# A change to a kernel

A Trainium2 kernel in Tile. Each change is traced through the code before it is run; then its result is given, and at the end why.

## The inputs

From the reference program:

~~~python
kernel_name = 'mk_adj_resnorm_d1_adj_256_054488'
def setup_inputs(seed: int = 0):
    np.random.seed(seed)
    _w = jnp.asarray
    def _rec_inputs():
        import jax
        import jax.numpy as jnp
        _gk = jax.random.key(seed)
        x = -7.109e-05 + 0.9999 * jax.random.normal(jax.random.fold_in(_gk, 1), (8, 2048, 256), jnp.float32)
        _a = jax.random.bernoulli(jax.random.fold_in(_gk, 2), 0.00390625, (2048, 2048))
        _a = jnp.logical_or(_a, jnp.swapaxes(_a, -1, -2))
        _a = jnp.logical_or(_a, jnp.eye(2048, dtype=bool))
        adj = _a.astype(jnp.int32)
        return x, adj
    x, adj = _rec_inputs()
    def _L0_gnn_setup():
        import jax, jax.numpy as jnp
        import numpy as np
        EPS = 1e-05
        def _layernorm(x, g, b):
            mu = jnp.mean(x, axis=-1, keepdims=True)
            var = jnp.mean(jnp.square(x - mu), axis=-1, keepdims=True)
            return (x - mu) * jax.lax.rsqrt(var + EPS) * g + b
        key = jax.random.key(seed)
        ks = jax.random.split(key, 8)
        F, N, C, H = (4096, 64, 256, 8)
        x = jax.random.normal(ks[0], (F, N, C), dtype=jnp.float32)
        adj = jax.random.randint(ks[1], (N, N), 0, 2, dtype=jnp.int32)
        adj = jnp.maximum(adj, jnp.eye(N, dtype=jnp.int32))
        s = 1.0 / np.sqrt(C)
        w_qkv = jax.random.normal(ks[2], (C, 3 * C), dtype=jnp.float32) * s
        w1 = jax.random.normal(ks[3], (C, C), dtype=jnp.float32) * s
        b1 = jnp.zeros((C,), dtype=jnp.float32)
        w2 = jax.random.normal(ks[4], (C, C), dtype=jnp.float32) * s
        b2 = jnp.zeros((C,), dtype=jnp.float32)
        ln1_g = jnp.ones((C,), jnp.float32)
        ln1_b = jnp.zeros((C,), jnp.float32)
        ln2_g = jnp.ones((C,), jnp.float32)
        ln2_b = jnp.zeros((C,), jnp.float32)
        return {'x': x, 'adj': adj, 'w_qkv': w_qkv, 'ln1_g': ln1_g, 'ln1_b': ln1_b, 'ln2_g': ln2_g, 'ln2_b': ln2_b, 'w1': w1, 'b1': b1, 'w2': w2, 'b2': b2}
    _L0_gnn_all = _L0_gnn_setup()
    _L0_gnn_in = {k: v for k, v in _L0_gnn_all.items() if k in ('w_qkv', 'ln1_g', 'ln1_b', 'ln2_g', 'ln2_b', 'w1', 'b1', 'w2', 'b2', )}
    del _L0_gnn_all
    return {
        "x": x,
        "adj": adj,
        "L0_gnn_w_qkv": _L0_gnn_in["w_qkv"],
        "L0_gnn_ln1_g": _L0_gnn_in["ln1_g"],
        "L0_gnn_ln1_b": _L0_gnn_in["ln1_b"],
        "L0_gnn_ln2_g": _L0_gnn_in["ln2_g"],
        "L0_gnn_ln2_b": _L0_gnn_in["ln2_b"],
        "L0_gnn_w1": _L0_gnn_in["w1"],
        "L0_gnn_b1": _L0_gnn_in["b1"],
        "L0_gnn_w2": _L0_gnn_in["w2"],
        "L0_gnn_b2": _L0_gnn_in["b2"],
    }
~~~

## The kernel

This version passes the check below.

~~~python
import math
from collections import deque
from contextlib import ExitStack
import concourse.bass as bass
import concourse.tile as tile
from concourse import mybir
from concourse._compat import with_exitstack
from concourse.masks import make_identity
F32 = mybir.dt.float32
BF16 = mybir.dt.bfloat16
I32 = mybir.dt.int32
I8 = mybir.dt.int8
F8 = mybir.dt.float8e5
AF = mybir.ActivationFunctionType
ALU = mybir.AluOpType
AX = mybir.AxisListType
P = 128
H = 8
D = 32
CH = 512
EPS = 1e-5
SUM_MIN = 1e-25
SUM_MAX = 1e19
BANK, MORE, WAIT, TURNED, ROOM, INPUTS = -1, -2, -3, -4, -5, -10
STEP, UNIT, TURN, KEPT = 2200, 1024, 1400, 2200
MASKED = -57344.0
CODE = -5.0
BIG = 2.0 ** 64
LOWEST = -3.0e38
def stats(nc, small, t, mhalf):
    st = small.tile([P, nc.vector.BN_STATS_DIM], F32, name="st")
    nc.vector.bn_stats(st, t)
    mv = small.tile([P, nc.vector.BN_AGGR_DIM], F32, name="mv")
    nc.vector.bn_aggr(mv, st)
    rs = small.tile([P, 1], F32, name="rs")
    nc.gpsimd.tensor_scalar(rs, mv[:, 1:2], EPS, 1.0, op0=ALU.add, op1=ALU.mult)
    nc.gpsimd.tensor_tensor(rs, rs, mhalf, ALU.pow)
    return mv, rs
def in_columns(nc, out, lhsT, rhs, start, stop):
    for r in range(0, P, D):
        nc.tensor.matmul(out[r:r + D], lhsT[:, r:r + D], rhs, start=start, stop=stop)
def normalize(nc, dst, t, mv, rs):
    nc.vector.tensor_scalar(dst, t, mv[:, 0:1], rs, op0=ALU.subtract, op1=ALU.mult)
@with_exitstack
def fast_path(ctx, tc, cst, x, adj, out, RS):
    nc = tc.nc
    F, N, C = x.shape
    NCK, TPC, MB = N // CH, CH // P, N // P
    LD = 3
    dp = ctx.enter_context(tc.tile_pool(name="dp", bufs=1, space=bass.MemoryType.DRAM))
    mkp = ctx.enter_context(tc.tile_pool(name="mkp", bufs=MB // 2 + 1))
    ld = ctx.enter_context(tc.tile_pool(name="ld", bufs=LD))
    kp = ctx.enter_context(tc.tile_pool(name="kp", bufs=3 * NCK - 2))
    qp = ctx.enter_context(tc.tile_pool(name="qp", bufs=4))
    vp = ctx.enter_context(tc.tile_pool(name="vp", bufs=3 * NCK - 2))
    pp = ctx.enter_context(tc.tile_pool(name="pp", bufs=12))
    work = ctx.enter_context(tc.tile_pool(name="work", bufs=1))
    yp = ctx.enter_context(tc.tile_pool(name="yp", bufs=3))
    op = ctx.enter_context(tc.tile_pool(name="op", bufs=1))
    small = ctx.enter_context(tc.tile_pool(name="small", bufs=4))
    ps_s = [ctx.enter_context(tc.tile_pool(name=f"ps_s{i}", bufs=1, space=bass.MemoryType.PSUM)) for i in range(3)]
    ps_x = [ctx.enter_context(tc.tile_pool(name=f"ps_x{i}", bufs=1, space=bass.MemoryType.PSUM)) for i in range(2)]
    ctx.enter_context(tc.manual_schedule())
    ident, identb, wqkv, w1s, w2s = cst["ident"], cst["identb"], cst["wqkv"], cst["w1s"], cst["w2s"]
    state = {"pair": 0, "side": None, "turn": 0, "turned": False, "holder": None, "tails": 0, "credit": 0}
    def columns(out, lhsT, rhs, start, stop):
        state["credit"] -= 4 * out.shape[-1]
        in_columns(nc, out, lhsT, rhs, start, stop)
    def transposes(ps, src, ident=ident):
        state["credit"] -= TURN
        for j, s in enumerate(src):
            nc.tensor.transpose(ps[:, j * P:(j + 1) * P], s, ident)
    def score_pair():
        i = state["pair"]
        state["pair"] = (i + 1) % 3
        return ps_s[i].tile([P, 2, CH], F32, name=f"s{i}")
    def bank(dt=F32):
        shape = [P, CH] if dt == F32 else [P, 2, CH]
        if state["side"] is not None:
            i = 1 - state["side"]
            return ps_x[i].tile(shape, dt, name=f"x{i}")
        i = state["turn"]
        state["turn"] = (i + 1) % 5
        pool = ps_s[i] if i < 3 else ps_x[i - 3]
        return pool.tile(shape, dt, name=f"s{i}" if i < 3 else f"x{i - 3}")
    live = [None] * LD
    def take(shape, dt):
        live.pop(0)
        live.append(ld.tile(shape, dt, name="in"))
        return live[-1]
    def give(t):
        live[:] = [None if u is t else u for u in live]
    MD = dp.tile([NCK, MB // 2, P, 2 * CH // 4], I32, name="md")
    MK = {}
    def words(mask):
        return mask.rearrange("p b q -> p (b q)").bitcast(I32)
    def mask_piece(t, qc, k):
        MK[t, qc, k] = mkp.tile([P, 2, CH], F8, name="mask")
        return MK[t, qc, k]
    def mask_blocks(qc, mc, cv, to=None):
        for half in range(2):
            yield BANK
            ps = bank(BF16)
            for r in range(2):
                for j in range(TPC):
                    rr = 2 * half + r
                    nc.tensor.transpose(ps[:, r, j * P:(j + 1) * P], cv[:, j, rr * P:(rr + 1) * P], identb)
            k = 2 * mc + half
            m = to[half] if to else mask_piece(0, qc, k)
            if half:
                nc.vector.tensor_tensor(m, ps, cst["ones"][:, 0:1, None].to_broadcast([P, 2, CH]), ALU.min, saturate=False)
            else:
                nc.scalar.copy(m.bitcast(I8), ps)
            nc.sync.dma_start(MD[qc, k], words(m))
    def load_mask(f, qc, k):
        nc.sync.dma_start(words(mask_piece(f, qc, k)), MD[qc, k])
    QT, KT, V, XT = {}, {}, {}, {}
    XD = [dp.tile([NCK, P, 2, CH], F32, name=f"xd{f}") for f in range(F)]
    def queries(f, c, xT):
        for g in range(2):
            yield from channels(QT, qp, "qT", (f, c, g), xT, g * P)
    def turn_rows(xc, xT):
        for a in range(2):
            yield BANK
            ps = bank()
            transposes(ps, [xc[:, j, a * P:(a + 1) * P] for j in range(TPC)])
            nc.scalar.copy(xT[:, a, :], ps)
    def turn(f, c):
        yield INPUTS - 2
        xc, xT = take([P, TPC, C], F32), take([P, 2, CH], F32)
        nc.sync.dma_start(xc, x[f, c * CH:(c + 1) * CH, :].rearrange("(j p) c -> p j c", p=P))
        yield 5
        yield from turn_rows(xc, xT)
        give(xc)
        yield 1
        nc.sync.dma_start(XD[f][c], xT)
        XT[f, c] = xT
        give(xT)
    def channels(store, pool, name, key, xT, k0):
        yield BANK
        ps = bank()
        for a in range(2):
            if a:
                yield MORE
            columns(ps, wqkv[:, a, k0:k0 + P], xT[:, a, :], start=(a == 0), stop=(a == 1))
        store[key] = pool.tile([P, CH], F32, name=name)
        nc.scalar.copy(store[key], ps)
    def reload(f, c):
        while (f, c) not in XT:
            yield 1
        yield INPUTS - 1
        xT = take([P, 2, CH], F32)
        nc.sync.dma_start(xT, XD[f][c])
        yield 5
        return xT
    def project(f, c, g, xT=None):
        if xT is None:
            xT = yield from reload(f, c)
            while len(KT) < (2 * f + g) * NCK + c:
                yield 1
        yield from channels(KT, kp, "kT", (f, c, g), xT, C + g * P)
        yield BANK
        ps = bank()
        for j in range(TPC):
            if j:
                yield MORE
            for a in range(2):
                columns(ps[:, j * P:(j + 1) * P], xT[:, a, j * P:(j + 1) * P],
                        wqkv[:, a, 2 * C + g * P:2 * C + (g + 1) * P], start=(a == 0), stop=(a == 1))
        v = vp.tile([P, TPC, P], F32, name="v")
        nc.scalar.copy(v, ps.rearrange("p (j c) -> p j c", c=P))
        V[f, c, g] = v
        give(xT)
    PT, O, OT, RC = {}, {}, {}, {}
    def scores(item):
        f, qc, g, mb = item
        pt = PT[item] = pp.tile([P, 4, CH], F32, name="p")
        ps2 = [score_pair() for _ in range(2)]
        for half in (1, 0):
            for j in range(2):
                r = D * (2 * half + j)
                nc.tensor.matmul(ps2[half][:, j, :], KT[f, mb // TPC, g][r:r + D, (mb % TPC) * P:(mb % TPC + 1) * P],
                                 QT[f, qc, g][r:r + D, :], start=True, stop=True)
        for half, ps in enumerate(ps2):
            nc.vector.tensor_tensor(pt[:, 2 * half:2 * half + 2, :], ps,
                                    MK[f, qc, mb // 2][:, mb % 2, None, :].to_broadcast([P, 2, CH]), ALU.add)
    def exponentials(item):
        nc.scalar.activation(PT[item], PT[item], AF.Exp, scale=1.0 / math.sqrt(D))
    LAST = MB - 1
    def values(item):
        f, qc, g, mb = item
        grp = (f, qc, g)
        if mb == 0:
            i = state["side"]
            O[grp] = ps_x[i].tile([P, CH], F32, name=f"x{i}")
        for h in range(4):
            r = D * h
            nc.tensor.matmul(O[grp][r:r + D, :], V[f, mb // TPC, g][:, mb % TPC, r:r + D], PT[item][:, h, :],
                             start=(mb == 0), stop=(mb == LAST))
        if mb == LAST:
            OT[grp] = op.tile([P, CH], F32, name=f"oT{g}")
            nc.scalar.copy(OT[grp], O.pop(grp))
    POOLED = (0, 3, 6, 8, 10, 12, 14)
    MOVED = ((1, 4, 7, 11), (2, 5, 9, 13))
    ALONE = 15
    ENDED = MB - 5
    SUM = 4
    def add_up(item):
        f, qc, g, mb = item
        for chain in MOVED:
            if mb in chain[1:] and not ((f, qc, g) == items[-1][:3] and mb >= ENDED):
                nc.gpsimd.dma_start(PT[f, qc, g, chain[0]], PT.pop(item), accum_op=ALU.add)
        if mb in POOLED[1:] and not ((f, qc, g) == items[-1][:3] and mb >= ENDED):
            first = PT[f, qc, g, POOLED[0]]
            nc.gpsimd.tensor_tensor(first, first, PT.pop(item), ALU.add)
    CALM = (LAST, 0, 1, 2, 3, 4)
    def calm():
        return 1 + (LAST - 1 - state["now"]) % MB if (state["now"] + 1) % MB not in CALM else 1
    def lag():
        return (4, 4, 4, 4, 2, 2, 2, 2, 2, 2, 3, 3, 3, 4, 4, 4)[state["now"] % MB]
    def norm(t, per=1):
        mv = small.tile([P, TPC, nc.vector.BN_AGGR_DIM], F32, name="mv")
        for j in range(TPC):
            st = small.tile([P, nc.vector.BN_STATS_DIM], F32, name="st")
            nc.vector.bn_stats(st, t[:, j, :])
            nc.vector.bn_aggr(mv[:, j, :], st)
            if j % per == per - 1:
                yield 1
        rs = small.tile([P, TPC], F32, name="rs")
        nc.gpsimd.tensor_scalar(rs, mv[:, :, 1], EPS, 1.0, op0=ALU.add, op1=ALU.mult)
        nc.gpsimd.tensor_tensor(rs, rs, cst["mhalf"], ALU.pow)
        nb = small.tile([P, TPC], F32, name="nb")
        nc.gpsimd.tensor_tensor(nb, mv[:, :, 0], rs, ALU.mult)
        nc.gpsimd.tensor_scalar(nb, nb, -1.0, 1.0, op0=ALU.mult, op1=ALU.mult)
        yield lag()
        for j in range(TPC):
            nc.scalar.activation(t[:, j, :], t[:, j, :], AF.Identity, bias=nb[:, j:j + 1], scale=rs[:, j:j + 1])
            if j % per == per - 1:
                yield 1
    def rows(v):
        return v[:, None, :].to_broadcast([P, TPC, C])
    def denominator(f, qc, g, ready):
        grp = (f, qc, g)
        blocks = [ALONE, MOVED[0][0], POOLED[0], MOVED[1][0]]
        late = {2: ready - 1, 3: ready + 1}
        if (f, qc, g) == items[-1][:3]:
            blocks = [POOLED[0], 11, 12, MOVED[0][0], 13, 14, MOVED[1][0], 15]
            late = {n: len(items) - k for n, k in ((2, 2), (3, 1), (4, 1), (5, 0), (6, 0), (7, 0))}
        yield BANK
        ps = bank()
        for n, block in enumerate(blocks):
            if n:
                yield MORE
            while state["now"] < late.get(n, 0):
                yield WAIT
            term = PT.pop((f, qc, g, block))
            state["credit"] -= 4 * CH
            for h in range(4):
                r = D * h
                nc.tensor.matmul(ps[r:r + D, :], cst["ones"], term[:, h, :], start=(n == 0), stop=(n == len(blocks) - 1))
        dT = op.tile([P, CH], F32, name="dT")
        nc.scalar.copy(dT, ps)
        yield 1
        yield BANK
        ps = bank()
        transposes(ps, [dT[:, j::TPC] for j in range(TPC)])
        if g == 0:
            RC[f, qc] = op.tile([P, TPC, H], F32, name="rc")
        rc = RC[f, qc]
        den = ps.rearrange("p (j c) -> p j c", c=P)[:, :, ::D]
        nc.vector.reciprocal(rc[:, :, 4 * g:4 * g + 4], den)
        nc.vector.tensor_tensor(RS[:, 0], RS[:, 0], den, ALU.add)
        nc.vector.tensor_tensor(RS[:, 1], RS[:, 1], den, ALU.min)
        if g == 1:
            begin = items.index((f, qc, g, LAST)) + SUM + 2
            start(begin, outcome(f, qc) if (f, qc) != (F - 1, NCK - 1) else finish(f, qc), begin)
    def outcome(f, qc):
        yield ROOM
        state["tails"] += 1
        xin = x[f, qc * CH:(qc + 1) * CH, :].rearrange("(p j) c -> p j c", p=P)
        y = yp.tile([P, TPC, C], F32, name="y")
        yield from divide(f, qc, y)
        nc.gpsimd.dma_start(y, xin, accum_op=ALU.add)
        begin = items.index((f, qc, 1, LAST)) + SUM + 2
        if (f, qc) == (F - 1, NCK - 2):
            xb = take([P, TPC, C], F32)
            nc.sync.dma_start(xb, xin)
            start(begin + 8, tail(f, qc, y, xin, begin + 11, 2, xb), begin + 11)
        else:
            start(begin + 10, tail(f, qc, y, xin, begin + 33), begin + 27)
    def divide(f, qc, y):
        rc = RC.pop((f, qc))
        for gg in range(2):
            oT = OT.pop((f, qc, gg))
            yield BANK
            ps = bank()
            transposes(ps, [oT[:, j::TPC] for j in range(TPC)])
            nc.vector.tensor_tensor(y[:, :, gg * P:(gg + 1) * P].rearrange("p j (h d) -> p j h d", d=D),
                                    ps.rearrange("p (j h d) -> p j h d", h=4, d=D),
                                    rc[:, :, 4 * gg:4 * gg + 4, None].to_broadcast([P, TPC, 4, D]), ALU.mult)
    def tail(f, qc, y, xin, due, per=1, xb=None):
        yield from norm(y, per)
        second = yield from feed_forward(y, xb is not None)
        start(state["now"] + 1, closing(f, qc, y, second, xin, per, xb), due)
    def closing(f, qc, y, second, xin, per, xb):
        yield from second
        yield 1
        z = y
        yield from norm(z, per)
        if xb is None:
            yield calm()
            nc.gpsimd.tensor_tensor(z, z, rows(cst["g2r"]), ALU.mult)
            nc.gpsimd.tensor_tensor(z, z, rows(cst["be2r"]), ALU.add)
            yield 1
            nc.gpsimd.dma_start(z, xin, accum_op=ALU.add)
            yield 7
        else:
            nc.gpsimd.tensor_tensor(z, z, rows(cst["g2r"]), ALU.mult)
            nc.gpsimd.tensor_tensor(z, z, xb, ALU.add)
            yield 2
        yield from norm(z, per if xb is None else TPC)
        nc.sync.dma_start(out[f, qc * CH:(qc + 1) * CH, :].rearrange("(p j) c -> p j c", p=P), z)
        state["tails"] -= 1
    def half_stats(t):
        mv = small.tile([P, 2, nc.vector.BN_AGGR_DIM], F32, name="mv")
        for j in range(2):
            st = small.tile([P, nc.vector.BN_STATS_DIM], F32, name="st")
            nc.vector.bn_stats(st, t[:, j, :])
            nc.vector.bn_aggr(mv[:, j, :], st)
        rs = small.tile([P, 2], F32, name="rs")
        nc.gpsimd.tensor_scalar(rs, mv[:, :, 1], EPS, 1.0, op0=ALU.add, op1=ALU.mult)
        nc.gpsimd.tensor_tensor(rs, rs, cst["mhalf"][:, 0:2], ALU.pow)
        return mv, rs
    def half_norm(t, mv, rs):
        nb = small.tile([P, 2], F32, name="nb")
        nc.vector.scalar_tensor_tensor(nb, mv[:, :, 0], -1.0, rs, op0=ALU.mult, op1=ALU.mult)
        for j in range(2):
            nc.scalar.activation(t[:, j, :], t[:, j, :], AF.Identity, bias=nb[:, j:j + 1], scale=rs[:, j:j + 1])
    def half_rows(h, y, xr, xb, yT, hT, dst):
        own = slice(2 * h, 2 * h + 2)
        q = slice(2 * h * P, 2 * (h + 1) * P)
        y, xr, xb = y[:, own], xr[:, own], xb[:, own]
        def row2(v):
            return v[:, None, :].to_broadcast([P, 2, C])
        nc.vector.tensor_tensor(y, y, xr, ALU.add)
        if h:
            yield
        found = half_stats(y)
        yield
        half_norm(y, *found)
        nc.gpsimd.tensor_tensor(xr, y, row2(cst["g1r"]), ALU.mult)
        nc.gpsimd.tensor_tensor(xr, xr, row2(cst["be1b2r"]), ALU.add)
        yield
        ps = bank()
        transposes(ps, [y[:, j, a * P:(a + 1) * P] for a in range(2) for j in range(2)])
        for a in range(2):
            nc.scalar.activation(yT[:, a, q], ps[:, a * 2 * P:(a + 1) * 2 * P], AF.Identity,
                                 bias=cst["be1c"][:, a:a + 1], scale=cst["g1c"][:, a:a + 1])
        yield
        ps = bank()
        for d in range(2):
            for a in range(2):
                columns(ps[:, d * 2 * P:(d + 1) * 2 * P], w1s[:, a, d * P:(d + 1) * P], yT[:, a, q], start=(a == 0), stop=(a == 1))
            nc.scalar.activation(hT[:, d, q], ps[:, d * 2 * P:(d + 1) * 2 * P], AF.Relu, bias=cst["b1s"][:, d:d + 1], scale=1.0)
        yield
        ps = bank()
        for j in range(2):
            for d in range(2):
                columns(ps[:, j * C:(j + 1) * C], hT[:, d, (2 * h + j) * P:(2 * h + j + 1) * P], w2s[:, d, :],
                        start=(d == 0), stop=(d == 1))
        z = y
        nc.vector.tensor_tensor(z, ps.rearrange("p (b c) -> p b c", c=C), xr, ALU.add)
        found = half_stats(z)
        yield
        half_norm(z, *found)
        yield
        nc.vector.tensor_tensor(z, z, row2(cst["g2r"]), ALU.mult)
        nc.vector.tensor_tensor(z, z, xb, ALU.add)
        found = half_stats(z)
        yield
        half_norm(z, *found)
        nc.sync.dma_start(dst[:, own], z)
    def finish(f, qc):
        y = yp.tile([P, TPC, C], F32, name="y")
        xr, xb = state["rows"]
        yield from divide(f, qc, y)
        yT, hT = (work.tile([P, 2, CH], F32, name=n) for n in ("turned", "hT"))
        dst = out[f, qc * CH:(qc + 1) * CH, :].rearrange("(p j) c -> p j c", p=P)
        both = [half_rows(h, y, xr, xb, yT, hT, dst) for h in range(2)]
        rounds = 0
        while both:
            for e in list(both):
                if next(e, both) is both:
                    both.remove(e)
            rounds += 1
            if rounds > 3:
                yield 1
    def feed_forward(y, soon):
        yield TURNED
        state["turned"] = True
        yT = work.tile([P, 2, CH], F32, name="turned")
        for a in range(2):
            yield BANK
            ps = bank()
            transposes(ps, [y[:, j, a * P:(a + 1) * P] for j in range(TPC)])
            nc.scalar.activation(yT[:, a, :], ps, AF.Identity, bias=cst["be1c"][:, a:a + 1], scale=cst["g1c"][:, a:a + 1])
        scaled = []
        def scale():
            nc.gpsimd.tensor_tensor(y, y, rows(cst["g1r"]), ALU.mult)
            nc.gpsimd.tensor_tensor(y, y, rows(cst["be1b2r"]), ALU.add)
            scaled.append(state["now"])
        def later():
            yield calm()
            scale()
        if soon:
            scale()
        else:
            start(state["now"], later(), state["now"])
        hT = work.tile([P, 2, CH], F32, name="hT")
        for d in range(2):
            yield BANK
            ps = bank()
            for a in range(2):
                if a:
                    yield MORE
                columns(ps, w1s[:, a, d * P:(d + 1) * P], yT[:, a, :], start=(a == 0), stop=(a == 1))
            nc.scalar.activation(hT[:, d, :], ps, AF.Relu, bias=cst["b1s"][:, d:d + 1], scale=1.0)
        state["turned"] = False
        return second_products(y, hT, scaled)
    def second_products(y, hT, scaled):
        while not scaled or state["now"] < scaled[0] + 4:
            yield 1
        z = y
        for jj in range(0, TPC, 2):
            yield BANK
            ps = bank()
            for j in range(jj, jj + 2):
                if j > jj:
                    yield MORE
                for d in range(2):
                    columns(ps[:, (j - jj) * C:(j - jj + 1) * C], hT[:, d, j * P:(j + 1) * P], w2s[:, d, :],
                            start=(d == 0), stop=(d == 1))
            nc.vector.tensor_tensor(z[:, jj:jj + 2, :], ps.rearrange("p (b c) -> p b c", c=C), z[:, jj:jj + 2, :], ALU.add)
    fill = []
    def start(t, gen, due):
        fill.append([t, gen, 1, due])
        fill.sort(key=lambda e: e[3])
    def resume(e, t):
        e[2] = next(e[1], None)
        state["holder"] = e if e[2] in (MORE, WAIT) else None if state["holder"] is e else state["holder"]
        if e[2] is None:
            fill.remove(e)
        elif e[2] > 0:
            e[0] = t + e[2]
    def advance(t, finish=False):
        state["credit"] = min(max(state["credit"], 0) + STEP, KEPT)
        state["now"] = t
        free = not state["holder"]
        def more():
            if state["holder"] and state["holder"][2] == WAIT:
                return False
            due = [e[3] for e in fill if e[2] == BANK and e[0] <= t or e is state["holder"]]
            return finish or state["credit"] >= UNIT or min(due) <= t
        if state["holder"]:
            resume(state["holder"], t)
            while state["holder"] and more():
                resume(state["holder"], t)
        inputs = True
        for e in list(fill):
            while e[2] is not None and e[0] <= t and e is not state["holder"]:
                if e[2] == BANK:
                    if not free or not more():
                        break
                    free = False
                elif e[2] < INPUTS:
                    inputs = inputs and not any(u is not None for u in live[:INPUTS - e[2]])
                    if not inputs:
                        break
                elif e[2] == TURNED and state["turned"] or e[2] == ROOM and state["tails"] == 3:
                    break
                resume(e, t)
            while e is state["holder"] and more():
                resume(e, t)
    items = [(f, qc, g, mb) for f in range(F) for qc in range(NCK) for g in range(2) for mb in range(MB)]
    LEAD = 2
    FRAME = 2 * NCK * MB
    def ask(f, c):
        xT = yield from reload(f, c)
        yield from queries(f, c, xT)
        give(xT)
    NEXT = {1: [(turn, 0)], 2: [(ask, 1)], 20: [(turn, 1)], 34: [(ask, 2)], 40: [(project, 0, 0)], 50: [(turn, 2)],
            60: [(project, 1, 0)], 66: [(ask, 3)], 72: [(turn, 3)], 98: [(ask, 0)], 100: [(project, 2, 0)],
            104: [(project, 3, 0)], 108: [(project, 0, 1)], 112: [(project, 1, 1)], 116: [(project, 2, 1)], 120: [(project, 3, 1)]}
    def begin():
        todo = deque((qc, c) for qc in range(NCK) for c in range(NCK))
        rows, cols = [], deque()
        def fetch():
            if todo:
                qc, c = todo.popleft()
                t = pp.tile([P, 4, CH], F32, name="p").bitcast(I32)
                nc.sync.dma_start(t, adj[qc * CH:(qc + 1) * CH, c * CH:(c + 1) * CH].rearrange("(j p) m -> p j m", p=P))
                cols.append((qc, c, t))
        for c in range(NCK):
            rows.append(pp.tile([P, 4, CH], F32, name="p"))
            xc = rows[c][:, 0:2, :].rearrange("p a (b c) -> p (a b) c", c=C)
            nc.sync.dma_start(xc, x[0, c * CH:(c + 1) * CH, :].rearrange("(j p) c -> p j c", p=P))
            fetch()
        fetch()
        while cols:
            qc, c, col = cols.popleft()
            if c % 2 == 0:
                two = pp.tile([P, 4, CH], F32, name="p").rearrange("p a q -> p (a q)").bitcast(BF16)
            cv = two[:, c % 2 * TPC * CH:(c % 2 + 1) * TPC * CH].rearrange("p (j m) -> p j m", m=CH)
            for half, what in enumerate((CODE, MASKED)):
                part = slice(half * 2 * P, (half + 1) * 2 * P)
                nc.vector.tensor_scalar(cv[:, :, part], col[:, :, part], 0.0, what, op0=ALU.is_le, op1=ALU.mult)
            fetch()
            xT = rows[c][:, 2:4, :]
            if qc == 0:
                yield from turn_rows(rows[c][:, 0:2, :].rearrange("p a (b c) -> p (a b) c", c=C), xT)
                nc.sync.dma_start(XD[0][c], xT)
                XT[0, c] = xT
                if c == 0:
                    yield from queries(0, 0, xT)
                yield from project(0, c, 0, xT)
            elif qc == 1:
                yield from project(0, c, 1, xT)
            if qc and c % 2 == 0:
                out4 = take([P, 4, 2, CH], F8)
                give(out4)
            yield from mask_blocks(qc, c, cv, [out4[:, c % 2 * 2 + i] for i in range(2)] if qc else None)
            if (qc, c) == (1, NCK - 1):
                for k in range(LEAD):
                    scores(items[k])
                exponentials(items[0])
    for _ in begin():
        pass
    state["side"] = 0
    for t, (f, qc, g, mb) in enumerate(items):
        if g == 1 and mb % 2 and (f + 1 < F or qc + 1 < NCK):
            load_mask(f + (qc + 1) // NCK, (qc + 1) % NCK, mb // 2)
        for what, *which in NEXT.get(t % FRAME, []):
            to = f if what is ask and which[0] else f + 1
            if to < F:
                at = (0, 0, 0) if what is turn else (which[0], 0, 0) if what is ask else (0, which[1], which[0] * TPC)
                start(t, what(to, *which), t + 3 * MB if what is turn else items.index((to, *at)) - LEAD - 1)
        if t == len(items) - MB // 2:
            xr, xb = state["rows"] = [take([P, TPC, C], F32) for _ in range(2)]
            nc.sync.dma_start(xr, x[f, qc * CH:(qc + 1) * CH, :].rearrange("(p j) c -> p j c", p=P))
        if t == len(items) - 2:
            nc.gpsimd.tensor_tensor(xb, xr, rows(cst["be2r"]), ALU.add)
        if t:
            advance(t)
        if t + 1 < len(items):
            exponentials(items[t + 1])
        if t + LEAD < len(items):
            nf, _, ng, nmb = items[t + LEAD]
            t0 = t
            while (nf, nmb // TPC, ng) not in V:
                advance(t0, finish=True)
                t0 += 1
            scores(items[t + LEAD])
        values(items[t])
        add_up(items[t])
        if mb == LAST and t + 1 < len(items):
            start(t + 2, denominator(f, qc, g, t + SUM), t + SUM + 4)
        if t == len(items) - 3:
            start(t, denominator(f, qc, g, t), t)
    t = len(items)
    state["side"] = None
    while fill:
        t += 1
        advance(t, finish=True)
@with_exitstack
def general_path(ctx, tc, cst, x, adj, out):
    nc = tc.nc
    F, N, C = x.shape
    NT, NCK, TPC = N // P, N // CH, CH // P
    keep = ctx.enter_context(tc.tile_pool(name="gkeep", bufs=1))
    wk = ctx.enter_context(tc.tile_pool(name="gwork", bufs=1))
    small = ctx.enter_context(tc.tile_pool(name="gsmall", bufs=2))
    psp = ctx.enter_context(tc.tile_pool(name="gps", bufs=2, space=bass.MemoryType.PSUM))
    ident = cst["ident"]
    wqkv, w1s, w2s = cst["wqkv"], cst["w1s"], cst["w2s"]
    qsel = keep.tile([P, 2], F32, name="qsel")
    for i in range(4):
        for par in range(2):
            nc.gpsimd.memset(qsel[i * D:(i + 1) * D, par:par + 1], 1.0 / math.sqrt(D) / BIG if i % 2 == par else 0.0)
    KT = keep.tile([P, 2, N], F32, name="gk")
    QT = keep.tile([P, 2, N], F32, name="gq")
    V = keep.tile([P, NT, C], F32, name="gv")
    with tc.For_i(0, F, 1) as f:
        for c in range(NCK):
            xc = wk.tile([P, TPC, C], F32, name="gx")
            nc.sync.dma_start(xc, x[bass.ds(f, 1), c * CH:(c + 1) * CH, :].rearrange("o (j p) c -> p (o j) c", p=P))
            xT = wk.tile([P, 2, CH], F32, name="gxT")
            ps = psp.tile([P, 2, CH], F32, name="g")
            for a in range(2):
                for j in range(TPC):
                    nc.tensor.transpose(ps[:, a, j * P:(j + 1) * P], xc[:, j, a * P:(a + 1) * P], ident)
            nc.scalar.copy(xT, ps)
            for dst, k0 in ((KT, C), (QT, 0)):
                ps = psp.tile([P, 2, CH], F32, name="g")
                for g in range(2):
                    for a in range(2):
                        nc.tensor.matmul(ps[:, g, :], wqkv[:, a, k0 + g * P:k0 + (g + 1) * P], xT[:, a, :],
                                         start=(a == 0), stop=(a == 1))
                nc.scalar.copy(dst[:, :, c * CH:(c + 1) * CH], ps)
            ps = psp.tile([P, 2, CH], F32, name="g")
            psv = ps.rearrange("p a (b c) -> p (a b) c", c=C)
            for j in range(TPC):
                for a in range(2):
                    nc.tensor.matmul(psv[:, j, :], xT[:, a, j * P:(j + 1) * P], wqkv[:, a, 2 * C:],
                                     start=(a == 0), stop=(a == 1))
            nc.scalar.copy(V[:, c * TPC:(c + 1) * TPC, :], psv)
        with tc.For_i(0, N, P) as n0:
            xs = wk.tile([P, C], F32, name="gxs")
            nc.sync.dma_start(xs, x[bass.ds(f, 1), bass.ds(n0, P), :].rearrange("o p c -> p (o c)"))
            ai = wk.tile([P, N], I32, name="gai")
            nc.sync.dma_start(ai, adj[bass.ds(n0, P), :])
            adjs = wk.tile([P, N], F32, name="gadj")
            nc.vector.tensor_scalar(adjs, ai, 0.0, -1.0, op0=ALU.is_le, op1=ALU.mult)
            q = wk.tile([P, 2, P], F32, name="gqn")
            nc.vector.tensor_copy(q, QT[:, :, bass.ds(n0, P)])
            qz = wk.tile([P, 2, 2, P], F32, name="gqz")
            for par in range(2):
                nc.vector.tensor_scalar(qz[:, :, par, :], q, qsel[:, par:par + 1], None, op0=ALU.mult)
            y = wk.tile([P, C], F32, name="gy")
            for h in range(H):
                g, i = divmod(h, 4)
                j, par = divmod(i, 2)
                sm = wk.tile([P, N], F32, name="gsm")
                mx = small.tile([P, NCK], F32, name="gmx")
                for mc in range(NCK):
                    ps = psp.tile([P, CH], F32, name="g")
                    nc.tensor.matmul(ps, qz[64 * j:64 * j + 64, g, par, :],
                                     KT[64 * j:64 * j + 64, g, mc * CH:(mc + 1) * CH], start=True, stop=True)
                    nc.vector.tensor_tensor_reduce(
                        out=sm[:, mc * CH:(mc + 1) * CH], in0=ps, in1=adjs[:, mc * CH:(mc + 1) * CH], scale=BIG,
                        scalar=LOWEST, op0=ALU.add, op1=ALU.max, accum_out=mx[:, mc:mc + 1])
                nb = small.tile([P, 1], F32, name="gnb")
                nc.vector.tensor_reduce(nb, mx, AX.X, ALU.max, negate=True)
                sums = small.tile([P, 1], F32, name="gsum")
                nc.scalar.activation(sm, sm, AF.Exp, bias=nb, scale=1.0, accum_out=sums)
                rsum = small.tile([P, 1], F32, name="grs")
                nc.vector.reciprocal(rsum, sums)
                o = psp.tile([P, D], F32, name="go")
                for mc in range(NCK):
                    pt = psp.tile([P, TPC, P], F32, name="g")
                    for r in range(TPC):
                        nc.tensor.transpose(pt[:, r, :], sm[:, mc * CH + r * P:mc * CH + (r + 1) * P], ident)
                    pts = wk.tile([P, TPC, P], F32, name="gpt")
                    nc.scalar.copy(pts, pt)
                    for r in range(TPC):
                        m = mc * TPC + r
                        nc.tensor.matmul(o, pts[:, r, :], V[:, m, h * D:(h + 1) * D], start=(m == 0), stop=(m == NT - 1))
                nc.vector.tensor_scalar(y[:, h * D:(h + 1) * D], o, rsum, None, op0=ALU.mult)
            nc.vector.tensor_tensor(y, y, xs, ALU.add)
            mv, rs = stats(nc, small, y, cst["mhalf"][:, 0:1])
            normalize(nc, y, y, mv, rs)
            nc.vector.tensor_tensor(y, y, cst["g1r"], ALU.mult)
            nc.vector.tensor_tensor(y, y, cst["be1r"], ALU.add)
            py = psp.tile([P, 2, P], F32, name="g")
            for a in range(2):
                nc.tensor.transpose(py[:, a, :], y[:, a * P:(a + 1) * P], ident)
            yT = wk.tile([P, 2, P], F32, name="gyT")
            nc.scalar.copy(yT, py)
            ph = psp.tile([P, 2, P], F32, name="g")
            for d in range(2):
                for a in range(2):
                    nc.tensor.matmul(ph[:, d, :], w1s[:, a, d * P:(d + 1) * P], yT[:, a, :], start=(a == 0), stop=(a == 1))
            hT = wk.tile([P, 2, P], F32, name="ghT")
            for d in range(2):
                nc.scalar.activation(hT[:, d, :], ph[:, d, :], AF.Relu, bias=cst["b1s"][:, d:d + 1], scale=1.0)
            pf = psp.tile([P, C], F32, name="g")
            for d in range(2):
                nc.tensor.matmul(pf, hT[:, d, :], w2s[:, d, :], start=(d == 0), stop=(d == 1))
            z = wk.tile([P, C], F32, name="gz")
            nc.vector.tensor_tensor(z, pf, y, ALU.add)
            nc.vector.tensor_tensor(z, z, cst["b2r"], ALU.add)
            mv, rs = stats(nc, small, z, cst["mhalf"][:, 0:1])
            normalize(nc, z, z, mv, rs)
            nc.vector.tensor_tensor(z, z, cst["g2r"], ALU.mult)
            nc.vector.tensor_tensor(z, z, cst["be2r"], ALU.add)
            nc.vector.tensor_tensor(z, z, xs, ALU.add)
            mv, rs = stats(nc, small, z, cst["mhalf"][:, 0:1])
            normalize(nc, z, z, mv, rs)
            nc.sync.dma_start(out[bass.ds(f, 1), bass.ds(n0, P), :].rearrange("o p c -> p (o c)"), z)
@with_exitstack
def kernel_body(
    ctx: ExitStack,
    tc: tile.TileContext,
    x: bass.AP,
    adj: bass.AP,
    w_qkv: bass.AP,
    ln1_g: bass.AP,
    ln1_b: bass.AP,
    ln2_g: bass.AP,
    ln2_b: bass.AP,
    w1: bass.AP,
    b1: bass.AP,
    w2: bass.AP,
    b2: bass.AP,
    out: bass.AP,
):
    nc = tc.nc
    F, N, C = x.shape
    assert C == H * D == 2 * P and N % CH == 0
    NCK, TPC = N // CH, CH // P
    const = ctx.enter_context(tc.tile_pool(name="const", bufs=1))
    cst = {}
    def weight(name, src):
        t = cst[name] = const.tile([P, 2, src.shape[1]], F32, name=name)
        nc.scalar.dma_start(t, src.rearrange("(a p) k -> p a k", p=P))
    def row_of(pool, name, v):
        t = cst[name] = pool.tile([P, C], F32, name=name)
        nc.gpsimd.dma_start(t, bass.AP(tensor=v.tensor, offset=v.offset, ap=[[0, P], [1, C]]))
    def cols_of(name, v):
        t = cst[name] = const.tile([P, 2], F32, name=name)
        nc.gpsimd.dma_start(t, v.rearrange("(a p) -> p a", p=P))
    weight("wqkv", w_qkv)
    weight("w1s", w1)
    weight("w2s", w2)
    cols_of("b1s", b1)
    cols_of("g1c", ln1_g)
    cols_of("be1c", ln1_b)
    for name, v in (("g1r", ln1_g), ("g2r", ln2_g), ("be2r", ln2_b), ("be1b2r", ln1_b)):
        row_of(const, name, v)
    with tc.tile_pool(name="tmp", bufs=1) as tmp:
        row_of(tmp, "b2r", b2)
        nc.gpsimd.tensor_tensor(cst["be1b2r"], cst["be1b2r"], cst.pop("b2r"), ALU.add)
    cst["ident"] = const.tile([P, P], F32, name="ident")
    make_identity(nc, cst["ident"])
    cst["identb"] = const.tile([P, P], BF16, name="identb")
    nc.vector.tensor_copy(cst["identb"], cst["ident"])
    cst["ones"] = const.tile([P, D], F32, name="ones")
    nc.gpsimd.memset(cst["ones"], 1.0)
    cst["mhalf"] = const.tile([P, TPC], F32, name="mhalf")
    nc.gpsimd.memset(cst["mhalf"], -0.5)
    RS = const.tile([P, 2, TPC, H // 2], F32, name="RS")
    nc.gpsimd.memset(RS[:, 0], 0.0)
    nc.gpsimd.memset(RS[:, 1], 1.0)
    fast_path(tc, cst, x, adj, out, RS)
    with tc.tile_pool(name="gd", bufs=1) as gd, \
            tc.tile_pool(name="gdp", bufs=1, space=bass.MemoryType.PSUM) as gdp:
        ok = gd.tile([P, 2], F32, name="ok")
        nc.vector.tensor_reduce(ok[:, 0:1], RS[:, 0].rearrange("p a b -> p (a b)"), AX.X, ALU.add)
        nc.vector.tensor_reduce(ok[:, 1:2], RS[:, 1].rearrange("p a b -> p (a b)"), AX.X, ALU.min)
        nc.vector.tensor_scalar(ok[:, 0:1], ok[:, 0:1], SUM_MAX, None, op0=ALU.is_le)
        nc.vector.tensor_scalar(ok[:, 1:2], ok[:, 1:2], SUM_MIN, None, op0=ALU.is_ge)
        ps = gdp.tile([2, 1], F32, name="okp")
        nc.tensor.matmul(ps, ok, cst["ones"][:, 0:1], start=True, stop=True)
        n_ok = gd.tile([2, 1], F32, name="nok")
        nc.vector.tensor_copy(n_ok, ps)
        ps1 = gdp.tile([1, 1], F32, name="okq")
        nc.tensor.matmul(ps1, n_ok, cst["ones"][0:2, 0:1], start=True, stop=True)
        bad = gd.tile([1, 1], I32, name="bad")
        nc.vector.tensor_scalar(bad, ps1, 2.0 * P, None, op0=ALU.is_lt)
        flag = nc.values_load(bad[0:1, 0:1], min_val=0, max_val=1)
    with tc.If(flag > 0):
        with tc.tile_pool(name="grow", bufs=1) as grow:
            row_of(grow, "be1r", ln1_b)
            row_of(grow, "b2r", b2)
            general_path(tc, cst, x, adj, out)
_PRE = "L0_gnn_"
_INS = ["x", "adj"] + [_PRE + n for n in ("w_qkv", "ln1_g", "ln1_b", "ln2_g", "ln2_b", "w1", "b1", "w2", "b2")]
_OUTS = [((8, 2048, 256), "float32")]
def kernel(**inputs):
    import numpy as _np
    import concourse.bacc as _bacc
    import concourse.tile as _tile
    from concourse import mybir as _mybir
    from concourse.bass_utils import run_bass_kernel_spmd as _run
    nc = _bacc.Bacc("TRN2", target_bir_lowering=False, num_devices=1)
    arrays, args = {}, []
    for name in _INS:
        a = _np.ascontiguousarray(inputs[name])
        arrays[f"in_{name}_dram"] = a
        args.append(nc.dram_tensor(f"in_{name}_dram", a.shape, _mybir.dt.from_np(a.dtype), kind="ExternalInput").ap())
    for i, (shape, dtype) in enumerate(_OUTS):
        dt = _mybir.dt.from_np(_np.dtype(dtype))
        args.append(nc.dram_tensor(f"out_{i}_dram", shape, dt, kind="ExternalOutput").ap())
    with _tile.TileContext(nc) as tc:
        kernel_body(tc, *args)
    r = _run(nc, [arrays], core_ids=[0])
    return r.results[0]["out_0_dram"]
~~~

## The check

Each version is built for the chip and then run in the instruction-level simulator with its race detector on. The run must end, and the outputs must be finite and agree with the reference within bounds. A version can fail by a data race, a semaphore race, a deadlock, NaN or inf, wrong values, a read of memory that it has not written, or a refusal by the build. The simulator fills memory that was never written with NaN and refuses most reads of bytes that still belong to an earlier tile. Tile gives a tile its slot at its first write; tiles of one tag take their slots in the order in which the code first writes them, while other ready work may be reordered; a deadlock over slots is found when the kernel is built.

## Change 1, to the kernel above

~~~diff
--- before.py
+++ after.py
@@ -55,7 +55,7 @@
     vp = ctx.enter_context(tc.tile_pool(name="vp", bufs=3 * NCK - 2))
     pp = ctx.enter_context(tc.tile_pool(name="pp", bufs=12))
     work = ctx.enter_context(tc.tile_pool(name="work", bufs=1))
-    yp = ctx.enter_context(tc.tile_pool(name="yp", bufs=3))
+    yp = ctx.enter_context(tc.tile_pool(name="yp", bufs=2))
     op = ctx.enter_context(tc.tile_pool(name="op", bufs=1))
     small = ctx.enter_context(tc.tile_pool(name="small", bufs=4))
     ps_s = [ctx.enter_context(tc.tile_pool(name=f"ps_s{i}", bufs=1, space=bass.MemoryType.PSUM)) for i in range(3)]
@@ -476,7 +476,7 @@
                     inputs = inputs and not any(u is not None for u in live[:INPUTS - e[2]])
                     if not inputs:
                         break
-                elif e[2] == TURNED and state["turned"] or e[2] == ROOM and state["tails"] == 3:
+                elif e[2] == TURNED and state["turned"] or e[2] == ROOM and state["tails"] == 2:
                     break
                 resume(e, t)
             while e is state["holder"] and more():
~~~

### Trace

1. Hunk one: `yp` goes from `bufs=3` to `bufs=2`; tag `"y"`, shape [P, 4, 256] F32, 4096 bytes per partition, so SBUF shrinks. Hunk two: the `ROOM` gate in `advance` closes at `state["tails"] == 2` instead of 3. No index, PSUM bank or other pool changes.

2. Does the gate match the pool? `outcome` does `yield ROOM`, then `state["tails"] += 1`, then `yp.tile`. `closing` subtracts after its final `nc.sync.dma_start(out...)`. Two counted tails hold two slots, so `outcome` never asks for a third. That closes the slot count for `outcome`; `finish` takes a `y` with no gate and is left to step 7.

3. What does a delayed `outcome` hold? `OT[grp] = op.tile(..., name=f"oT{g}")` lives in `op` with `bufs=1`, and so does `"rc"`. `divide` reads `OT.pop((f, qc, gg))` only after `ROOM`. The next `oT0` is written by `nc.scalar.copy(OT[grp], O.pop(grp))` at the next chunk's g=0, mb=15. With E the index of (f, qc, 1, 15), `outcome` starts at E+6 and the next `oT0` write comes at E+16. The gate may therefore delay an outcome by about ten steps at most.

4. How long does a tail live? Take (0,0), E=31. `advance` resets credit to 2200 each step, so one new bank user can start per step.
 - Outcome at 37; `tail` starts at begin+10 = 47. `norm` does statistics at 47–50 and `rs` at 51; `lag()` with 51%16=3 is 4, so activations run at 55–58 and it ends at 59.
 - `feed_forward` transposes at 59 and 60, with products up to about 64. `later` starts at 61 and `calm()` gives 2, so scaling is at 63; `second_products` may ask from 67.
 - The denominator of (0,1,1), whose LAST is 63, starts at 65 and holds the holder until `late[3]` = 68. Its transpose bank at 69 has due 69, ahead of the closing's due 70. Then `divide` of (0,1) takes 70 and 71, also due 69. The second products thus land near 72–73, and certainly not before 70.

5. From there: `yield 1`, then `norm` over about twelve steps, ending near 86. `calm()` at now=86: 86%16=6 and 7 is not in `CALM`, so 1+(14-6)=9, giving 95. Would a faster run escape that wait? It needs now%16 at most 3, i.e. `norm` ending by 83, hence second products ending by 70; two banks starting no earlier than 70 cannot do it. So the scaling is at 95, the accumulate DMA at 96, and `yield 7` gives 103. The last `norm`: statistics at 103–106, `rs` at 107, `lag()` with 107%16=11 is 3, activations at 110–113. The output DMA and `tails -= 1` come at 114.

6. Now the gate. Outcome (0,0) at 37 makes tails 1, and (0,1) near 70 makes it 2. Outcome (0,2), whose LAST is 95, asks near 101–102 and finds `tails == 2`. It stays at `ROOM` until 114. Item 111 is (0,3,0,15): `values(items[111])` writes the new `oT0` while (0,2)'s `oT0` has not been read. Under the old limit of 3, outcome (0,2) entered at once, and tail (0,0) ended at 114, before the fourth request near 133.

 Could the scheduler move the old reads earlier? `ctx.enter_context(tc.manual_schedule())` is in force, and those reads are issued only from step 114, behind the products of items 112 and 113. The copy on ScalarE at 111 waits for the old tile's release. The release needs PE transposes queued after the values of item 112 onward. Those values need `exponentials` issued on ScalarE; item 113's comes after the blocked copy. The Trainium skill's PSUM page says ScalarE is strict FIFO and matmuls run in program order, so nothing passes and the cycle is closed.

7. Remaining place: `finish` takes an ungated `y`. With two slots it needs at most one earlier tail whose last use comes later. This lies at the end, long after item 111, and cannot be met first.

8. Weighing: the sum of slots is legal, and every operand is unchanged, so no space or operand refusal is expected. The first failure is a slot cycle on `oT0`, certain from the host-side schedule, with 111 before 114. The forecast is a deadlock, found while the kernel is built.

Verdict before the run: it deadlocks (chance of passing: 4 in 100).

### Result

The version deadlocked.

~~~text
DeadlockException: Deadlock detected!
Tile y_27395 (needed by I-27401, InstTensorTensor from kernel.py::298) is waiting for a slot of tag 'y' (without tag= or offset=, a tile's tag is its name) of pool 'yp' (bufs=2); all of that tag's slots are held by y_26090, y_26820.
If the tiles on a line above must be live at the same time, raise bufs= for their tag or give some of them another tag.
  line 783, in kernel: with _tile.TileContext(nc) as tc:
~~~

## Trying a fix

The message names no `oT0`: y_27395 gets no slot in `yp` (bufs=2), held by y_26090 and y_26820, and the write at I-27401 is the product in `divide`. The high numbers likely put it at the last chunk, in `finish(7, 3)`, with (7,1) and (7,2) holding the slots. `bufs=2` left no third slot. `outcome` waits at `ROOM`; `finish` does not. It is due at 1029, while both tails run to about 1042. Its `half_stats` likely also emits `small` tiles `"st"` and `"mv"`, unwritable before its `y`, ahead of those of the older tails' last `norm`; tag order then closes the cycle. The repair can emit one tail's last use before `finish` takes `y`. The same gate does that and keeps two buffers; a separate tag would restore the space.

~~~diff
--- before.py
+++ after.py
@@ -382,4 +382,5 @@
         nc.sync.dma_start(dst[:, own], z)
     def finish(f, qc):
+        yield ROOM
         y = yp.tile([P, TPC, C], F32, name="y")
         xr, xb = state["rows"]
~~~

`finish` now resumes only after a `closing` has issued its output DMA and lowered `tails` below 2, so every use of one older `y` precedes the new tile. The closing loop keeps calling `advance` while `fill` is non-empty, so the gate opens. No later chunk needs `oT0`, `oT1` or `rc`, and no space is added. The remaining risk is a second cycle, over `oT0` or over `hT`; the message names neither, so a pass is likely. Chance of passing: 87 in 100.

The patched version passed the check.

The run confirms that gating `finish` cures the fault with two slots kept; the patched version was not run on a chip. It gives up the overlap of its `divide` with both open tails. The pass does not prove the cycle described. By hand count "about 1042" should be 1033 and 1034, and the last `"st"` and `"mv"` of both tails are emitted before those of `half_stats`, so "tag order then closes the cycle" is false.

## Why change 1 failed

`outcome` passes `yield ROOM` and is counted in `tails`; `finish` called `yp.tile` with neither. Two admitted tails can fill both slots, and `finish` needs a third.

By hand count `finish` enters at 1029, while (7,1) issues its output DMA at 1033 and (7,2) at 1034 (after 1023 the next `advance` is at 1025).

Under `manual_schedule()` their remaining work lies behind the blocked write. The last `bn_stats` of (7,2), at 1030, follows it on VectorE. On ScalarE the `half_norm` activations of `finish`, issued at 1030, need the blocked `y` and precede the last activation of (7,1) at 1032. Neither slot can be released. The deciding rule, from the message, is that a tile waits while all slots of its tag are held; `bufs=3` protected the same lines before.

With the gate, `finish` enters once `tails` has fallen to 1, behind the last use of one older `y`.

On a chip. The build stops while the instructions are being ordered, so no program exists and nothing reaches a chip.

The trace in hindsight. A deadlock came, but by a wrong cause: the message names `y`, not `oT0`, and the patched version keeps the gate at 2.

Step 4, "Outcome at 37": the denominator starts the outcome within step 37 while `advance` walks a copy of `fill`, so it enters at 38; the tail still starts at 47. Step 3, "`outcome` starts at E+6", is the same slip: E+7 is the earliest. "Has due 69": `t + SUM + 4` is 71, so the closing, due 70, takes the bank at 69; "not before 70" falls too, and the products end at 71. The denominator's transposes come at 72 and `divide` of (0,1) at 73 and 74, not 70 and 71.

Step 5, "second products ending by 70": ending at 71 suffices. `norm` runs from 72 to 83, where `calm()` gives 1; scaling is at 84, the DMA at 85, the end at 104, not 114.

Step 6, "(0,1) near 70": that outcome enters at 73. "Asks near 101–102" and "stays at `ROOM` until 114": the denominator of (0,2) gets its transpose bank only at 104, so the outcome asks at 105, when `tails` is 1, and divides at 105 and 106, before 111.

Step 7, "cannot be met first": two earlier tails are open at 1029, where the step allows at most one. Step 8 repeats the `oT0` cycle.

To carry over. When a pool's `bufs` and its admission limit are lowered together, list every allocation of that tag and check that each passes the gate. For one that does not, count the holders at its first write and see whether their last uses are queued behind it.
